# A change to a kernel

A Trainium2 kernel in Tile. Each change is traced through the code before it is run; then its result is given, and at the end why.

## The inputs

From the reference program:

~~~python
kernel_name = 'mk_conv_preact_d1_conv_nchw32_a35970'
def setup_inputs(seed: int = 0):
    np.random.seed(seed)
    _w = jnp.asarray
    def _rec_inputs():
        import jax
        import jax.numpy as jnp
        _gk = jax.random.key(seed)
        x = -0.0002928 + 1 * jax.random.normal(jax.random.fold_in(_gk, 1), (8, 32, 128, 128), jnp.float32)
        return x
    x = _rec_inputs()
    def _L0_conv_setup():
        import jax, jax.numpy as jnp
        import numpy as np
        key = jax.random.key(seed)
        k1, k2, k3 = jax.random.split(key, 3)
        x = jax.random.normal(k1, (8, 32, 128, 128), dtype=jnp.float32)
        weight = jax.random.normal(k2, (32, 32, 3, 3), dtype=jnp.float32)
        bias = jax.random.normal(k3, (32,), dtype=jnp.float32)
        return {'x': x, 'weight': weight, 'bias': bias, 'stride': 1, 'padding': 1}
    _L0_conv_all = _L0_conv_setup()
    _L0_conv_in = {k: v for k, v in _L0_conv_all.items() if k in ('weight', 'bias', )}
    del _L0_conv_all
    return {
        "x": x,
        "L0_conv_weight": _L0_conv_in["weight"],
        "L0_conv_bias": _L0_conv_in["bias"],
    }
~~~

## The kernel

This version passes the check below.

~~~python
from contextlib import ExitStack
import concourse.bass as bass
import concourse.tile as tile
from concourse import mybir
from concourse._compat import with_exitstack
F32 = mybir.dt.float32
AF = mybir.ActivationFunctionType
ALU = mybir.AluOpType
P = 128
EPS = 1e-5
FFT = 256
STATS = 8
BANK = 512
NSIGN = 8
@with_exitstack
def conv_preact_kernel(
    ctx: ExitStack,
    tc: tile.TileContext,
    x: bass.AP,
    wb: bass.AP,
    out: bass.AP,
):
    nc = tc.nc
    NPAIR, _, _, H, W = x.shape
    B = 2 * NPAIR
    C = P // 4
    LO = (FFT - 2 * H) // 4 - 1
    N = H - LO
    ROWS = 11
    NCHUNK = N // ROWS
    NSTAT = H // STATS
    cpool = ctx.enter_context(tc.tile_pool(name="const", bufs=1))
    xpool = ctx.enter_context(tc.tile_pool(name="x", bufs=1))
    spool = ctx.enter_context(tc.tile_pool(name="small", bufs=2))
    ps_conv = ctx.enter_context(tc.tile_pool(name="ps_conv", bufs=2, space=bass.MemoryType.PSUM))
    ps_stat = ctx.enter_context(tc.tile_pool(name="ps_stat", bufs=1, space=bass.MemoryType.PSUM))
    pairs = [xpool.tile([P, 2, H, W], F32, name=f"x{pair}") for pair in range(NPAIR)]
    xts = [pairs[img // 2][:, img % 2] for img in range(B)]
    wb_sb = cpool.tile([C, 9 * C + 4 * (1 + NSIGN)], F32, name="wb_sb")
    for img in range(2):
        for half in range(2):
            rows = slice(half * H // 2, (half + 1) * H // 2)
            nc.sync.dma_start(xts[img][:, rows, :], x[0, :, img, rows, :])
            if img == 0 and half == 0:
                nc.sync.dma_start(wb_sb, wb)
    for img in range(2):
        nc.sync.dma_start(xts[2 + img], x[1, :, img])
    for pair in range(2, NPAIR):
        nc.sync.dma_start(pairs[pair], x[pair])
    pair = cpool.tile([P, P // 2, 2], F32, name="pair")
    nc.gpsimd.memset(pair, 0.125)
    nc.gpsimd.affine_select(
        out=pair, in_=pair, pattern=[[-2, P // 2], [0, 2]], base=0,
        channel_multiplier=1, compare_op=ALU.is_ge, fill=0.0,
    )
    nc.gpsimd.affine_select(
        out=pair, in_=pair, pattern=[[2, P // 2], [0, 2]], base=1,
        channel_multiplier=-1, compare_op=ALU.is_ge, fill=0.0,
    )
    w_sb = cpool.tile([P, 4 * P], F32, name="w_sb")
    nc.gpsimd.memset(w_sb, 0.0)
    eps = cpool.tile([P, 1], F32, name="eps")
    nc.vector.memset(eps, EPS * FFT * FFT)
    pair2 = pair.rearrange("p a b -> p (a b)")
    avg = cpool.tile([P, P], F32, name="avg")
    nc.vector.tensor_add(avg[:, 0 : 2 * C], pair2[:, 0 : 2 * C], pair2[:, 2 * C : 4 * C])
    nc.vector.tensor_add(avg[:, 2 * C : 3 * C], avg[:, 0:C], avg[:, C : 2 * C])
    for k in (0, 1, 3):
        nc.vector.tensor_copy(avg[:, k * C : (k + 1) * C], avg[:, 2 * C : 3 * C])
    warm = cpool.tile([P, 1], F32, name="warm")
    nc.scalar.activation(warm, eps, AF.Sqrt)
    bs_sb = cpool.tile([P, 1 + NSIGN], F32, name="bs_sb")
    bias_sb, signs = bs_sb[:, 0:1], bs_sb[:, 1:]
    taps = wb_sb[:, 0 : 9 * C].rearrange("p (a b o) -> p a b o", a=3, b=3)
    w6 = w_sb.rearrange("p (dr dc r q o) -> p dr dc r q o", dr=2, dc=2, r=2, q=2)
    places = {
        0: ((0, slice(0, 1), slice(2, 3)), (1, slice(0, 2), slice(0, 2))),
        1: ((0, slice(0, 2), slice(1, 3)), (1, slice(1, 2), slice(0, 1))),
    }
    for rin in range(2):
        for cin in range(2):
            q = 2 * rin + cin
            to = slice(q * C, (q + 1) * C)
            of = 9 * C + q * (1 + NSIGN)
            nc.scalar.activation(bs_sb[to, :], wb_sb[:, of : of + 1 + NSIGN], AF.Identity)
            for dr, r, a in places[rin]:
                for dc, c, b in places[cin]:
                    nc.scalar.activation(w6[to, dr, dc, r, c, :], taps[:, a, b, :], AF.Identity)
    gs = [cpool.tile([P, N, N], F32, name=f"g{k}") for k in range(2)]
    stats = [cpool.tile([P, NSTAT, 6], F32, name=f"stats{img}") for img in range(B)]
    mvs, ps_ms, pss = {}, {}, {}
    def take_stats(img, first, last):
        for s in range(first, last):
            nc.vector.bn_stats(
                stats[img][:, s, :],
                xts[img][:, STATS * s : STATS * (s + 1), :].rearrange("p h w -> p (h w)"),
            )
    def aggregate(img):
        mv = spool.tile([P, 2], F32, tag="mv", name=f"mv{img}")
        nc.vector.bn_aggr(mv, stats[img].rearrange("p n s -> p (n s)"))
        terms = spool.tile([P, NSIGN + 1], F32, tag="terms", name=f"terms{img}")
        nc.scalar.activation(terms[:, 0:NSIGN], signs, AF.Identity, scale=mv[:, 0:1])
        nc.scalar.activation(
            terms[:, NSIGN:], mv[:, 1:2], AF.Identity, bias=eps, scale=float(FFT * FFT)
        )
        mvs[img] = terms
    def group(img):
        ps_ms[img] = ps_stat.tile([P, NSIGN + 1], F32, tag="ps_m", name=f"ps_m{img}")
        nc.tensor.matmul(ps_ms[img], avg, mvs[img], start=True, stop=True)
    def normalize(img):
        xt, g, ps_m = xts[img], gs[img % 2], ps_ms[img]
        contrasts = ps_m[:, 1:NSIGN]
        square = spool.tile([P, NSIGN - 1], F32, tag="square", name=f"square{img}")
        var = spool.tile([P, 2], F32, tag="var", name=f"var{img}")
        nc.scalar.activation(square, contrasts, AF.Square, accum_out=var[:, 0:1])
        nc.vector.tensor_copy(var[:, 1:2], ps_m[:, NSIGN:])
        std = spool.tile([P, 1], F32, tag="std", name=f"std{img}")
        nc.scalar.activation(std, var[:, 0:1], AF.Sqrt, bias=var[:, 1:2])
        rstd = spool.tile([P, 2], F32, tag="rstd", name=f"rstd{img}")
        nc.vector.reciprocal(rstd[:, 0:1], std)
        nc.scalar.activation(rstd[:, 1:2], ps_m[:, 0:1], AF.Identity, scale=rstd[:, 0:1])
        for rows in (slice(0, ROWS + 1), slice(ROWS + 1, N)):
            nc.scalar.activation(
                g[:, rows, :], xt[:, LO + rows.start : LO + rows.stop, LO:W], AF.Identity,
                bias=rstd[:, 1:2], scale=rstd[:, 0:1],
            )
    def add_bias(img):
        xt = xts[img]
        low = xt[:, N:H, :].rearrange("p h w -> p (h w)")
        nc.scalar.activation(low, low, AF.Identity, bias=bias_sb)
        right = xt[:, 0:N, N:W]
        nc.scalar.activation(right, right, AF.Identity, bias=bias_sb)
    def multiply(img, n):
        g = gs[img % 2]
        if n == 0:
            pss[img] = ps_conv.tile([P, NCHUNK, BANK], F32, tag="ps", name=f"ps{img}")
        ps = pss[img][:, n, 0 : ROWS * N].rearrange("p (r w) -> p r w", w=N)
        for k in range(4):
            dr, dc = k // 2, k % 2
            rows = min(ROWS, N - dr - n * ROWS)
            top = n * ROWS + dr
            nc.tensor.matmul(
                ps[:, 0:rows, 0 : N - dc], w_sb[:, k * P : (k + 1) * P],
                g[:, top : top + rows, dc:N],
                start=(k == 0), stop=(k == 3),
            )
    def add(img, first, last):
        part = xts[img][:, first * ROWS : last * ROWS, 0:N]
        nc.vector.scalar_tensor_tensor(
            part.rearrange("p (n r) w -> p n r w", r=ROWS),
            in0=pss[img][:, first:last, 0 : ROWS * N].rearrange("p n (r w) -> p n r w", w=N),
            scalar=bias_sb, in1=part.rearrange("p (n r) w -> p n r w", r=ROWS),
            op0=ALU.add, op1=ALU.add,
        )
    def store(img, first, last):
        nc.sync.dma_start(out[img // 2, :, img % 2, first:last, :], xts[img][:, first:last, :])
    ps_w = ps_stat.tile([P, BANK], F32, tag="ps_w", name="ps_w")
    def keep_warm(first, times):
        piece = xts[0][:, first : first + STATS, :].rearrange("p h w -> p (h w)")
        for _ in range(times):
            nc.tensor.matmul(ps_w, avg, piece, start=True, stop=True)
    keep_warm(H // 2, 2)
    take_stats(0, 0, NSTAT)
    aggregate(0)
    group(0)
    keep_warm(0, 1)
    normalize(0)
    add_bias(0)
    take_stats(1, 0, NSTAT)
    for img in range(B):
        more = img + 1 < B
        multiply(img, 0)
        multiply(img, 1)
        if more:
            aggregate(img + 1)
        if img:
            add(img - 1, 0, NCHUNK)
            if img == 2 or img == 4:
                nc.sync.dma_start(out[img // 2 - 1], pairs[img // 2 - 1])
            elif img > 4:
                store(img - 1, 0, H)
        if more:
            group(img + 1)
            normalize(img + 1)
            add_bias(img + 1)
        multiply(img, 2)
        if img + 2 < B:
            take_stats(img + 2, 0, NSTAT)
    store(B - 1, N, H)
    add(B - 1, 0, 2)
    add(B - 1, 2, NCHUNK)
    store(B - 1, 0, N)
def kernel(x, L0_conv_weight, L0_conv_bias):
    import numpy as np
    import concourse.bacc as bacc
    from concourse.bass_utils import run_bass_kernel_spmd
    x = np.asarray(x)
    B, C, H, W = x.shape
    weight = np.asarray(L0_conv_weight)
    bits = [(-1.0) ** (np.arange(4 * C) // k % 2) for k in (2 * C, C, 1)]
    signs = -np.ones((4 * C, NSIGN), x.dtype)
    for k in range(1, NSIGN):
        signs[:, k] = FFT * np.prod([b for j, b in enumerate(bits) if k >> j & 1], axis=0)
    arrays = {
        "x_dram": np.ascontiguousarray(
            x.reshape(B // 2, 2, C, H // 2, 2, W // 2, 2).transpose(0, 4, 6, 2, 1, 3, 5)
        ).reshape(B // 2, 4 * C, 2, H // 2, W // 2),
        "wb_dram": np.concatenate(
            [
                weight.transpose(1, 2, 3, 0).reshape(C, 9 * C),
                np.concatenate(
                    [np.broadcast_to(np.asarray(L0_conv_bias).reshape(C, 1), (4, C, 1)),
                     signs.reshape(4, C, NSIGN)],
                    axis=2,
                ).transpose(1, 0, 2).reshape(C, 4 * (1 + NSIGN)),
            ],
            axis=1,
        ),
    }
    nc = bacc.Bacc("TRN2", target_bir_lowering=False, num_devices=1)
    args = [
        nc.dram_tensor(name, a.shape, mybir.dt.from_np(a.dtype), kind="ExternalInput").ap()
        for name, a in arrays.items()
    ]
    shape = arrays["x_dram"].shape
    args.append(nc.dram_tensor("out_dram", shape, F32, kind="ExternalOutput").ap())
    with tile.TileContext(nc) as tc, tc.manual_schedule():
        conv_preact_kernel(tc, *args)
    r = run_bass_kernel_spmd(nc, [arrays], core_ids=[0])
    out = np.asarray(r.results[0]["out_dram"]).reshape(B // 2, 2, 2, C, 2, H // 2, W // 2)
    return np.ascontiguousarray(out.transpose(0, 4, 3, 5, 1, 6, 2)).reshape(B, C, H, W)
~~~

## The check

Each version is built for the chip and then run in the instruction-level simulator with its race detector on. The run must end, and the outputs must be finite and agree with the reference within bounds. A version can fail by a data race, a semaphore race, a deadlock, NaN or inf, wrong values, a read of memory that it has not written, or a refusal by the build. The simulator fills memory that was never written with NaN and refuses most reads of bytes that still belong to an earlier tile. Tile gives a tile its slot at its first write; tiles of one tag take their slots in the order in which the code first writes them, while other ready work may be reordered; a deadlock over slots is found when the kernel is built.

## Change 1, to the kernel above

~~~diff
--- before.py
+++ after.py
@@ -1,8 +1,5 @@
-from contextlib import ExitStack
 import concourse.bass as bass
-import concourse.tile as tile
 from concourse import mybir
-from concourse._compat import with_exitstack
 F32 = mybir.dt.float32
 AF = mybir.ActivationFunctionType
 ALU = mybir.AluOpType
@@ -12,15 +9,49 @@
 STATS = 8
 BANK = 512
 NSIGN = 8
-@with_exitstack
-def conv_preact_kernel(
-    ctx: ExitStack,
-    tc: tile.TileContext,
-    x: bass.AP,
-    wb: bass.AP,
-    out: bass.AP,
-):
-    nc = tc.nc
+LANDED = 16
+class Queues:
+    def __init__(self, nc):
+        self.nc = nc
+        self.names = {"pe": nc.tensor, "dve": nc.vector, "act": nc.scalar, "pool": nc.gpsimd, "sp": nc.sync}
+        self.sems = {}
+        self.done = {}
+        self.seen = {name: {} for name in self.names}
+        for name in self.names:
+            if name != "sp":
+                self.sems[name] = nc.alloc_semaphore(f"done_{name}")
+                self.done[name] = 0
+    def semaphore(self, name):
+        self.sems[name] = self.nc.alloc_semaphore(name)
+        self.done[name] = 0
+    def _learn(self, name, token):
+        for of, value in token.items():
+            self.seen[name][of] = max(self.seen[name].get(of, 0), value)
+    def __call__(self, name, emit, *needs, mark=False, adds=None):
+        engine, seen = self.names[name], self.seen[name]
+        waits = {}
+        for token, of in needs:
+            if seen.get(of, 0) < token[of]:
+                waits[of] = max(waits.get(of, 0), token[of])
+        for token, of in needs:
+            self._learn(name, token)
+        waits = list(waits.items())
+        for of, value in waits[:-1]:
+            engine.wait_ge(self.sems[of], value)
+        op = emit(engine)
+        if waits:
+            of, value = waits[-1]
+            op.wait_op(self.sems[of], value, "sem-ge")
+        if adds is not None:
+            of, by = adds, LANDED
+        elif mark:
+            of, by = name, 1
+        else:
+            return None
+        op.then_inc(self.sems[of], by)
+        self.done[of] += by
+        return {**seen, of: self.done[of]}, of
+def conv_preact_kernel(nc: bass.Bass, x: bass.AP, wb: bass.AP, out: bass.AP):
     NPAIR, _, _, H, W = x.shape
     B = 2 * NPAIR
     C = P // 4
@@ -29,47 +60,63 @@
     ROWS = 11
     NCHUNK = N // ROWS
     NSTAT = H // STATS
-    cpool = ctx.enter_context(tc.tile_pool(name="const", bufs=1))
-    xpool = ctx.enter_context(tc.tile_pool(name="x", bufs=1))
-    spool = ctx.enter_context(tc.tile_pool(name="small", bufs=2))
-    ps_conv = ctx.enter_context(tc.tile_pool(name="ps_conv", bufs=2, space=bass.MemoryType.PSUM))
-    ps_stat = ctx.enter_context(tc.tile_pool(name="ps_stat", bufs=1, space=bass.MemoryType.PSUM))
-    pairs = [xpool.tile([P, 2, H, W], F32, name=f"x{pair}") for pair in range(NPAIR)]
+    def sbuf(name, *shape):
+        return nc.alloc_sbuf_tensor(name, list(shape), F32).ap()
+    def psum(name, *shape):
+        return nc.alloc_psum_tensor(name, list(shape), F32).ap()
+    put = Queues(nc)
+    pairs = [sbuf(f"x{pair}", P, 2, H, W) for pair in range(NPAIR)]
     xts = [pairs[img // 2][:, img % 2] for img in range(B)]
-    wb_sb = cpool.tile([C, 9 * C + 4 * (1 + NSIGN)], F32, name="wb_sb")
+    wb_sb = sbuf("wb_sb", C, 9 * C + 4 * (1 + NSIGN))
+    loaded = {}
+    def load(to, of):
+        name = f"load{len(put.sems)}"
+        put.semaphore(name)
+        return put("sp", lambda sp: sp.dma_start(to, of), adds=name)
     for img in range(2):
+        loaded[img] = []
         for half in range(2):
             rows = slice(half * H // 2, (half + 1) * H // 2)
-            nc.sync.dma_start(xts[img][:, rows, :], x[0, :, img, rows, :])
+            loaded[img].append((rows.stop, load(xts[img][:, rows, :], x[0, :, img, rows, :])))
             if img == 0 and half == 0:
-                nc.sync.dma_start(wb_sb, wb)
+                weights_in = load(wb_sb, wb)
     for img in range(2):
-        nc.sync.dma_start(xts[2 + img], x[1, :, img])
+        loaded[2 + img] = [(H, load(xts[2 + img], x[1, :, img]))]
     for pair in range(2, NPAIR):
-        nc.sync.dma_start(pairs[pair], x[pair])
-    pair = cpool.tile([P, P // 2, 2], F32, name="pair")
-    nc.gpsimd.memset(pair, 0.125)
-    nc.gpsimd.affine_select(
-        out=pair, in_=pair, pattern=[[-2, P // 2], [0, 2]], base=0,
-        channel_multiplier=1, compare_op=ALU.is_ge, fill=0.0,
+        loaded[2 * pair] = loaded[2 * pair + 1] = [(H, load(pairs[pair], x[pair]))]
+    def rows_in(img, last):
+        return [token for k, (_, token) in enumerate(loaded[img]) if k == 0 or loaded[img][k - 1][0] < last]
+    pair = sbuf("pair", P, P // 2, 2)
+    w_sb = sbuf("w_sb", P, 4 * P)
+    eps = sbuf("eps", P, 1)
+    avg = sbuf("avg", P, P)
+    warm = sbuf("warm", P, 1)
+    pair_ok = put("pool", lambda e: e.memset(pair, 0.125), mark=True)
+    for step, base in ((-1, 0), (1, 1)):
+        pair_ok = put(
+            "pool",
+            lambda e: e.affine_select(
+                out=pair, in_=pair, pattern=[[2 * step, P // 2], [0, 2]], base=base,
+                channel_multiplier=-step, compare_op=ALU.is_ge, fill=0.0,
+            ),
+            pair_ok, mark=True,
+        )
+    w_zero = put("pool", lambda e: e.memset(w_sb, 0.0), mark=True)
+    eps_ok = put("dve", lambda e: e.memset(eps, EPS * FFT * FFT), mark=True)
+    pair2 = pair.rearrange("p a b -> p (a b)")
+    sums = put(
+        "dve", lambda e: e.tensor_add(avg[:, 0 : 2 * C], pair2[:, 0 : 2 * C], pair2[:, 2 * C : 4 * C]),
+        pair_ok, mark=True,
     )
-    nc.gpsimd.affine_select(
-        out=pair, in_=pair, pattern=[[2, P // 2], [0, 2]], base=1,
-        channel_multiplier=-1, compare_op=ALU.is_ge, fill=0.0,
+    sums = put(
+        "dve", lambda e: e.tensor_add(avg[:, 2 * C : 3 * C], avg[:, 0:C], avg[:, C : 2 * C]), sums, mark=True
     )
-    w_sb = cpool.tile([P, 4 * P], F32, name="w_sb")
-    nc.gpsimd.memset(w_sb, 0.0)
-    eps = cpool.tile([P, 1], F32, name="eps")
-    nc.vector.memset(eps, EPS * FFT * FFT)
-    pair2 = pair.rearrange("p a b -> p (a b)")
-    avg = cpool.tile([P, P], F32, name="avg")
-    nc.vector.tensor_add(avg[:, 0 : 2 * C], pair2[:, 0 : 2 * C], pair2[:, 2 * C : 4 * C])
-    nc.vector.tensor_add(avg[:, 2 * C : 3 * C], avg[:, 0:C], avg[:, C : 2 * C])
     for k in (0, 1, 3):
-        nc.vector.tensor_copy(avg[:, k * C : (k + 1) * C], avg[:, 2 * C : 3 * C])
-    warm = cpool.tile([P, 1], F32, name="warm")
-    nc.scalar.activation(warm, eps, AF.Sqrt)
-    bs_sb = cpool.tile([P, 1 + NSIGN], F32, name="bs_sb")
+        avg_ok = put(
+            "dve", lambda e: e.tensor_copy(avg[:, k * C : (k + 1) * C], avg[:, 2 * C : 3 * C]), sums, mark=True
+        )
+    put("act", lambda e: e.activation(warm, eps, AF.Sqrt), eps_ok)
+    bs_sb = sbuf("bs_sb", P, 1 + NSIGN)
     bias_sb, signs = bs_sb[:, 0:1], bs_sb[:, 1:]
     taps = wb_sb[:, 0 : 9 * C].rearrange("p (a b o) -> p a b o", a=3, b=3)
     w6 = w_sb.rearrange("p (dr dc r q o) -> p dr dc r q o", dr=2, dc=2, r=2, q=2)
@@ -77,96 +124,145 @@
         0: ((0, slice(0, 1), slice(2, 3)), (1, slice(0, 2), slice(0, 2))),
         1: ((0, slice(0, 2), slice(1, 3)), (1, slice(1, 2), slice(0, 1))),
     }
-    for rin in range(2):
-        for cin in range(2):
-            q = 2 * rin + cin
-            to = slice(q * C, (q + 1) * C)
-            of = 9 * C + q * (1 + NSIGN)
-            nc.scalar.activation(bs_sb[to, :], wb_sb[:, of : of + 1 + NSIGN], AF.Identity)
-            for dr, r, a in places[rin]:
-                for dc, c, b in places[cin]:
-                    nc.scalar.activation(w6[to, dr, dc, r, c, :], taps[:, a, b, :], AF.Identity)
-    gs = [cpool.tile([P, N, N], F32, name=f"g{k}") for k in range(2)]
-    stats = [cpool.tile([P, NSTAT, 6], F32, name=f"stats{img}") for img in range(B)]
-    mvs, ps_ms, pss = {}, {}, {}
-    def take_stats(img, first, last):
-        for s in range(first, last):
-            nc.vector.bn_stats(
-                stats[img][:, s, :],
-                xts[img][:, STATS * s : STATS * (s + 1), :].rearrange("p h w -> p (h w)"),
+    def spread(to, of):
+        return put("act", lambda e: e.activation(to, of, AF.Identity), weights_in, w_zero, mark=True)
+    for q in range(4):
+        rin, cin = q // 2, q % 2
+        to = slice(q * C, (q + 1) * C)
+        of = 9 * C + q * (1 + NSIGN)
+        bias_ok = spread(bs_sb[to, :], wb_sb[:, of : of + 1 + NSIGN])
+        for dr, r, a in places[rin]:
+            for dc, c, b in places[cin]:
+                w_ok = spread(w6[to, dr, dc, r, c, :], taps[:, a, b, :])
+    gs = [sbuf(f"g{k}", P, N, N) for k in range(2)]
+    stats = [sbuf(f"stats{img}", P, NSTAT, 6) for img in range(B)]
+    mvs = [sbuf(f"mv{k}", P, 2) for k in range(B)]
+    terms = [sbuf(f"terms{k}", P, NSIGN + 1) for k in range(B)]
+    squares = [sbuf(f"square{k}", P, NSIGN - 1) for k in range(B)]
+    variances = [sbuf(f"var{k}", P, 2) for k in range(B)]
+    stds = [sbuf(f"std{k}", P, 1) for k in range(B)]
+    rstds = [sbuf(f"rstd{k}", P, 2) for k in range(B)]
+    pss = [psum(f"ps{k}", P, NCHUNK, BANK) for k in range(2)]
+    ps_ms = psum("ps_m", P, BANK)
+    ps_w = psum("ps_w", P, BANK)
+    stats_ok, terms_ok, group_ok, means_read, normal, conv_ok, biased, added = {}, {}, {}, {}, {}, {}, {}, {}
+    warm_ok = None
+    def take_stats(img):
+        for s in range(NSTAT):
+            stats_ok[img] = put(
+                "dve",
+                lambda e: e.bn_stats(
+                    stats[img][:, s, :],
+                    xts[img][:, STATS * s : STATS * (s + 1), :].rearrange("p h w -> p (h w)"),
+                ),
+                *rows_in(img, STATS * (s + 1)), mark=s == NSTAT - 1,
             )
     def aggregate(img):
-        mv = spool.tile([P, 2], F32, tag="mv", name=f"mv{img}")
-        nc.vector.bn_aggr(mv, stats[img].rearrange("p n s -> p (n s)"))
-        terms = spool.tile([P, NSIGN + 1], F32, tag="terms", name=f"terms{img}")
-        nc.scalar.activation(terms[:, 0:NSIGN], signs, AF.Identity, scale=mv[:, 0:1])
-        nc.scalar.activation(
-            terms[:, NSIGN:], mv[:, 1:2], AF.Identity, bias=eps, scale=float(FFT * FFT)
-        )
-        mvs[img] = terms
+        mv, t = mvs[img], terms[img]
+        mv_ok = put(
+            "dve", lambda e: e.bn_aggr(mv, stats[img].rearrange("p n s -> p (n s)")), stats_ok[img], mark=True
+        )
+        put("act", lambda e: e.activation(t[:, 0:NSIGN], signs, AF.Identity, scale=mv[:, 0:1]), mv_ok, bias_ok)
+        terms_ok[img] = put(
+            "act",
+            lambda e: e.activation(t[:, NSIGN:], mv[:, 1:2], AF.Identity, bias=eps, scale=float(FFT * FFT)),
+            mark=True,
+        )
     def group(img):
-        ps_ms[img] = ps_stat.tile([P, NSIGN + 1], F32, tag="ps_m", name=f"ps_m{img}")
-        nc.tensor.matmul(ps_ms[img], avg, mvs[img], start=True, stop=True)
+        group_ok[img] = put(
+            "pe",
+            lambda e: e.matmul(ps_ms[:, 0 : NSIGN + 1], avg, terms[img], start=True, stop=True),
+            terms_ok[img], avg_ok, *means_read.get(img - 1, ()), mark=True,
+        )
     def normalize(img):
-        xt, g, ps_m = xts[img], gs[img % 2], ps_ms[img]
-        contrasts = ps_m[:, 1:NSIGN]
-        square = spool.tile([P, NSIGN - 1], F32, tag="square", name=f"square{img}")
-        var = spool.tile([P, 2], F32, tag="var", name=f"var{img}")
-        nc.scalar.activation(square, contrasts, AF.Square, accum_out=var[:, 0:1])
-        nc.vector.tensor_copy(var[:, 1:2], ps_m[:, NSIGN:])
-        std = spool.tile([P, 1], F32, tag="std", name=f"std{img}")
-        nc.scalar.activation(std, var[:, 0:1], AF.Sqrt, bias=var[:, 1:2])
-        rstd = spool.tile([P, 2], F32, tag="rstd", name=f"rstd{img}")
-        nc.vector.reciprocal(rstd[:, 0:1], std)
-        nc.scalar.activation(rstd[:, 1:2], ps_m[:, 0:1], AF.Identity, scale=rstd[:, 0:1])
+        xt, g, var, std, rstd = xts[img], gs[img % 2], variances[img], stds[img], rstds[img]
+        square_ok = put(
+            "act",
+            lambda e: e.activation(squares[img], ps_ms[:, 1:NSIGN], AF.Square, accum_out=var[:, 0:1]),
+            group_ok[img], mark=True,
+        )
+        copied = put(
+            "dve", lambda e: e.tensor_copy(var[:, 1:2], ps_ms[:, NSIGN : NSIGN + 1]), group_ok[img], mark=True
+        )
+        std_ok = put(
+            "act", lambda e: e.activation(std, var[:, 0:1], AF.Sqrt, bias=var[:, 1:2]), square_ok, copied, mark=True
+        )
+        rstd_ok = put("dve", lambda e: e.reciprocal(rstd[:, 0:1], std), std_ok, mark=True)
+        shift_ok = put(
+            "act",
+            lambda e: e.activation(rstd[:, 1:2], ps_ms[:, 0:1], AF.Identity, scale=rstd[:, 0:1]),
+            rstd_ok, mark=True,
+        )
+        means_read[img] = (copied, shift_ok)
+        normal[img] = []
         for rows in (slice(0, ROWS + 1), slice(ROWS + 1, N)):
-            nc.scalar.activation(
-                g[:, rows, :], xt[:, LO + rows.start : LO + rows.stop, LO:W], AF.Identity,
-                bias=rstd[:, 1:2], scale=rstd[:, 0:1],
+            normal[img].append(
+                put(
+                    "act",
+                    lambda e: e.activation(
+                        g[:, rows, :], xt[:, LO + rows.start : LO + rows.stop, LO:W], AF.Identity,
+                        bias=rstd[:, 1:2], scale=rstd[:, 0:1],
+                    ),
+                    shift_ok, *rows_in(img, H), *conv_ok.get(img - 2, ()), mark=True,
+                )
             )
     def add_bias(img):
         xt = xts[img]
         low = xt[:, N:H, :].rearrange("p h w -> p (h w)")
-        nc.scalar.activation(low, low, AF.Identity, bias=bias_sb)
         right = xt[:, 0:N, N:W]
-        nc.scalar.activation(right, right, AF.Identity, bias=bias_sb)
+        free = [*normal[img]] + ([warm_ok] if img == 0 else [])
+        biased[img] = [
+            put("act", lambda e: e.activation(part, part, AF.Identity, bias=bias_sb), *free, mark=True)
+            for part in (low, right)
+        ]
     def multiply(img, n):
         g = gs[img % 2]
-        if n == 0:
-            pss[img] = ps_conv.tile([P, NCHUNK, BANK], F32, tag="ps", name=f"ps{img}")
-        ps = pss[img][:, n, 0 : ROWS * N].rearrange("p (r w) -> p r w", w=N)
+        ps = pss[img % 2][:, n, 0 : ROWS * N].rearrange("p (r w) -> p r w", w=N)
         for k in range(4):
             dr, dc = k // 2, k % 2
             rows = min(ROWS, N - dr - n * ROWS)
             top = n * ROWS + dr
-            nc.tensor.matmul(
-                ps[:, 0:rows, 0 : N - dc], w_sb[:, k * P : (k + 1) * P],
-                g[:, top : top + rows, dc:N],
-                start=(k == 0), stop=(k == 3),
+            needs = [w_ok, normal[img][min(n, 1)]] + added.get(img - 2, [])
+            ok = put(
+                "pe",
+                lambda e: e.matmul(
+                    ps[:, 0:rows, 0 : N - dc], w_sb[:, k * P : (k + 1) * P],
+                    g[:, top : top + rows, dc:N],
+                    start=(k == 0), stop=(k == 3),
+                ),
+                *needs, mark=k == 3,
             )
+        conv_ok[img] = [ok]
     def add(img, first, last):
-        part = xts[img][:, first * ROWS : last * ROWS, 0:N]
-        nc.vector.scalar_tensor_tensor(
-            part.rearrange("p (n r) w -> p n r w", r=ROWS),
-            in0=pss[img][:, first:last, 0 : ROWS * N].rearrange("p n (r w) -> p n r w", w=N),
-            scalar=bias_sb, in1=part.rearrange("p (n r) w -> p n r w", r=ROWS),
-            op0=ALU.add, op1=ALU.add,
-        )
-    def store(img, first, last):
-        nc.sync.dma_start(out[img // 2, :, img % 2, first:last, :], xts[img][:, first:last, :])
-    ps_w = ps_stat.tile([P, BANK], F32, tag="ps_w", name="ps_w")
+        part = xts[img][:, first * ROWS : last * ROWS, 0:N].rearrange("p (n r) w -> p n r w", r=ROWS)
+        ps = pss[img % 2][:, first:last, 0 : ROWS * N].rearrange("p n (r w) -> p n r w", w=N)
+        ok = put(
+            "dve",
+            lambda e: e.scalar_tensor_tensor(part, in0=ps, scalar=bias_sb, in1=part, op0=ALU.add, op1=ALU.add),
+            *conv_ok[img], bias_ok, mark=True,
+        )
+        added.setdefault(img, []).append(ok)
+    put.semaphore("stored")
+    def store(to, of, *needs):
+        return put("sp", lambda sp: sp.dma_start(to, of), *needs, adds="stored")
+    def finished(*imgs):
+        return [token for img in imgs for token in (*biased[img], *added[img])]
     def keep_warm(first, times):
         piece = xts[0][:, first : first + STATS, :].rearrange("p h w -> p (h w)")
         for _ in range(times):
-            nc.tensor.matmul(ps_w, avg, piece, start=True, stop=True)
+            ok = put(
+                "pe", lambda e: e.matmul(ps_w, avg, piece, start=True, stop=True),
+                avg_ok, *rows_in(0, H), mark=True,
+            )
+        return ok
     keep_warm(H // 2, 2)
-    take_stats(0, 0, NSTAT)
+    take_stats(0)
     aggregate(0)
     group(0)
-    keep_warm(0, 1)
+    warm_ok = keep_warm(0, 1)
     normalize(0)
     add_bias(0)
-    take_stats(1, 0, NSTAT)
+    take_stats(1)
     for img in range(B):
         more = img + 1 < B
         multiply(img, 0)
@@ -176,20 +272,29 @@
         if img:
             add(img - 1, 0, NCHUNK)
             if img == 2 or img == 4:
-                nc.sync.dma_start(out[img // 2 - 1], pairs[img // 2 - 1])
+                store(out[img // 2 - 1], pairs[img // 2 - 1], *finished(img - 2, img - 1))
             elif img > 4:
-                store(img - 1, 0, H)
+                store(out[(img - 1) // 2, :, (img - 1) % 2], xts[img - 1], *finished(img - 1))
         if more:
             group(img + 1)
             normalize(img + 1)
             add_bias(img + 1)
         multiply(img, 2)
         if img + 2 < B:
-            take_stats(img + 2, 0, NSTAT)
-    store(B - 1, N, H)
+            take_stats(img + 2)
+    xt, to = xts[B - 1], out[NPAIR - 1, :, 1]
+    store(to[:, N:H, :], xt[:, N:H, :], biased[B - 1][0])
     add(B - 1, 0, 2)
     add(B - 1, 2, NCHUNK)
-    store(B - 1, 0, N)
+    stored = store(to[:, 0:N, :], xt[:, 0:N, :], biased[B - 1][1], *added[B - 1])
+    seen = {**put.seen["sp"]}
+    for of, value in stored[0].items():
+        seen[of] = max(seen.get(of, 0), value)
+    assert all(seen.get(of, 0) == done for of, done in put.done.items()), (seen, put.done)
+    nc.sync.wait_ge(put.sems["stored"], put.done["stored"])
+    numbers = sorted(sem.num for sem in put.sems.values())
+    assert numbers == list(range(numbers[0], numbers[0] + len(numbers)))
+    nc.sync.sem_clear(range(numbers[0], numbers[-1] + 1))
 def kernel(x, L0_conv_weight, L0_conv_bias):
     import numpy as np
     import concourse.bacc as bacc
@@ -224,8 +329,7 @@
     ]
     shape = arrays["x_dram"].shape
     args.append(nc.dram_tensor("out_dram", shape, F32, kind="ExternalOutput").ap())
-    with tile.TileContext(nc) as tc, tc.manual_schedule():
-        conv_preact_kernel(tc, *args)
+    conv_preact_kernel(nc, *args)
     r = run_bass_kernel_spmd(nc, [arrays], core_ids=[0])
     out = np.asarray(r.results[0]["out_dram"]).reshape(B // 2, 2, 2, C, 2, H // 2, W // 2)
     return np.ascontiguousarray(out.transpose(0, 4, 3, 5, 1, 6, 2)).reshape(B, C, H, W)
~~~

### Trace

1. The diff, hunk by hunk.
- Tile imports go. `Queues` arrives: semaphores `done_pe/dve/act/pool`, `loadN` and `stored`; tokens carry what the issuing engine has seen.
- Pools become fixed tensors; each load gets its own semaphore.
- Setup of `pair`, `w_sb`, `eps`, `avg`, `warm` is reissued through `put`.
- `spread` fills `bs_sb` and `w6`. Small tiles become one per image. PSUM holds `ps0`, `ps1` (3 banks each), `ps_m` and `ps_w` (one bank each).
- `aggregate`, `group`, `normalize`, `add_bias`, `multiply`, `add`, `store` and `keep_warm` get hand-written waits.
- The tail adds two asserts, a wait on `stored` and `sem_clear`.
- `TileContext` is removed.

2. Numbers. H=W=64, B=8, LO=(256-128)//4-1=31, N=33, NCHUNK=3, NSTAT=8. PSUM is 3+3+1+1=8 banks, all there are. SBUF per partition: 4×32 KiB for `pairs`, 2×4356 B for `gs`, about 7 KiB else, near 144 KiB of about 208.

3. Mechanism. Several waits become `wait_ge` lines plus one `wait_op` on the instruction. `_learn` merges only the tokens needed. A returned token holds `seen` plus the new count, so an engine does not know its own count unless it waited. Lambdas run at once inside `put`, so loop variables bind correctly. Nine loads have nine semaphores, each waited at 16.

4. Setup. The `pool` chain waits 1, then 2; `sums` waits pool>=3; the second add waits dve>=2; the copies wait dve>=3. `avg_ok` is dve=6, the last copy only. The three copies write disjoint columns, and the Trainium skill, "PSUM — Partial Sum Buffer", states that the ScalarE, VectorE and GpSimdE queues are strict FIFO and engine-attached increments fire on completion, so dve>=6 covers them. `spread` waits `weights_in` and pool>=4; 4×5=20 marks, `bias_ok` act=16, `w_ok` act=20. The first ACT op of `aggregate(0)` waits act>=16 before reading `signs`. `eps` was waited by `warm`.

5. Loads against stats. For image 0, `rows_in(0, last)` adds the second half when 32<last, that is from s=4 (last=40, rows 32-39). Correct. `bn_aggr` waits `stats_ok`, the mark on s=7.

6. `ps_m`, image 0. DVE counts: stats 7, `mv_ok` 8. ACT: `terms_ok` 21. PE: warm-ups 1, 2, `group(0)` 3, warm-up 4. Then:
`activation(squares[img], ps_ms[:, 1:NSIGN], AF.Square, ...), group_ok[img]` on ACT waits pe>=3.
`tensor_copy(var[:, 1:2], ps_ms[:, NSIGN : NSIGN + 1]), group_ok[img]` on DVE waits pe>=3.
Does anything order these two reads? The token `group_ok[0]` holds act=21, dve=8, pe=3; `square_ok` is act=22 and is not among the needs of `copied`. The previous DVE op is `bn_aggr`, already finished. The previous ACT op is the `terms` write, also finished. Both engines are released by the same increment and read columns 1-7 and column 8 of the one bank, all 128 partitions.

7. Is read against read harmless here? The same PSUM page states that two engines on one bank and quadrant at once raise `PSUM_COLLISION`, a ScalarE read with a VectorE read included, and disjoint columns included; readers mostly get wrong data. Tile serialized any same-bank pair of two engines within a tensor, and that wait left with `TileContext`. `std_ok` waits on both but orders only what follows them. So the pair is unordered, first at `normalize(0)` and again for images 1 to 7: a bank conflict.

8. Rest of `ps_m`. `shift_ok` reads column 0 on ACT after `rstd_ok`, which follows `std_ok`, which follows `copied`; ordered. `group(img)` waits `means_read[img-1]`=(`copied`, `shift_ok`), and `shift_ok` carries `square_ok` through `std_ok`. The overwrite is safe.

9. `var`. ACT writes column 0, DVE column 1: disjoint SBUF bytes, each written before `std` reads them.

10. `gs`. `normalize(img)` writes `gs[img%2]` after `conv_ok[img-2]`. In trip img=1, `normalize(2)` finds `conv_ok[0]` set by `multiply(0,2)` in trip 0, the last chunk. `multiply(img,0)` reads rows 0-11, written by `normal[0]` (`slice(0,12)`). Chunk 1 reads rows 11-22 and waits `normal[1]`, and PE has already learned `normal[0]`. Chunk 2 with dr=1 has rows=10, top=23, ending at 33. In bounds.

11. `pss`. `multiply(2,0)` waits `added[0]`, set in trip 1. `add(0,...)` in trip 1 waits `conv_ok[0]`, chunk 2; matmuls complete in program order, so chunks 0 and 1 are done. Meanwhile PE writes `ps1`, other banks. In the last trip `multiply(7,·)` waits `added[5]` from trip 6. k=0 with `start` writes all 11×33 values that `add` reads.

12. `xts`. `add_bias` overwrites rows 33-63 and columns 33-63, which `normalize` reads; `free` holds both `normal` tokens, which carry `stats_ok` through `mv_ok`. For image 0, `warm_ok` (pe>=4) covers the warm-up reads of rows 0-7 and 32-39. `add` writes rows and columns 0-32, overlapping the normalize read at 31-32; `conv_ok` carries `normal[img][1]`, closing that. Its region is disjoint from `low` and `right`.

13. Stores. Each in the loop waits `finished(...)`. The last two cover rows 33-63 after `biased[7][0]` and rows 0-32 after `biased[7][1]` and both adds. Trips 2, 4, 5, 6, 7 store images 0-1, 2-3, 4, 5, 6. Seven stores give 112; the only wait on `stored` is at 112, which needs every increment.

14. Tail assert. The last DVE mark is `add(7,2,3)`, the last ACT mark `biased[7][1]`, the last PE mark `multiply(7,2)`, carried by `added[7]`; pool=4 and the load counts travel through `w_ok` and `normal`. `stored[0]` holds 112. The assert is met. Whether the semaphore numbers are consecutive depends on the allocator, which is not printed.

15. `sem_clear`. It follows the SP wait at 112. The final store waited for the last marked op of ACT and DVE and through them PE; the last pool op is `w_zero`, known through `spread`. Every wait precedes such a marked op in its queue, so the clear comes after all waits. All waits name tokens issued earlier in program order, so no cycle forms.

16. Weighing. The build appears to hold, and the SBUF hazards and semaphore counts close on quoted lines. One fault stays open: the ACT `Square` and the DVE `tensor_copy` read bank `ps_m` with only `group_ok` between them and the matmul, unordered on every schedule and met at image 0, before any store or clear. The forecast is a data race in the form of a PSUM bank conflict.

Verdict before the run: it fails with a data race (chance of passing: 22 in 100).

### Result

The version failed with a data race.

~~~text
PsumBankConflict: PSUM bank conflict (core 0): Activation READ(ps_m) and the earlier DVE READ(ps_m) both use PSUM bank 6, partitions 0-31, and nothing orders them: the earlier instruction is DVE instruction #16 and engine Activation is only synchronized with DVE instructions through #15.
Prior Instruction I-109 : DVE TensorCopy wait:S[done_pe]>=3 out=[dt.float32@var0_set+1:[[2, 128], [1, 1]]] in=[dt.float32@ps_m_set+8:[[512, 128], [1, 1]]]  update:S[done_dve]++1
Current Instruction I-108 : ACT Activation wait:S[done_pe]>=3 out=[dt.float32@square0_set:[[7, 128], [1, 7]], dt.float32@var0_set:[[2, 128], [1, 1]]] in=[dt.float32@ps_m_set+1:[[512, 128], [1, 7]], 0, 1, 0] func=ActivationFunctionType.Square  update:S[done_act]++1
~~~

## Trying a fix

Steps 6 and 7 found it: I-108, the ACT `Square`, and I-109, the DVE `TensorCopy`, both wait only for `S[done_pe]>=3` and read `ps_m`, bank 6. The repair adds `square_ok` to the needs of `copied`, which orders the pair for every image.

~~~diff
--- before.py
+++ after.py
@@ -183,5 +183,5 @@
         )
         copied = put(
-            "dve", lambda e: e.tensor_copy(var[:, 1:2], ps_ms[:, NSIGN : NSIGN + 1]), group_ok[img], mark=True
+            "dve", lambda e: e.tensor_copy(var[:, 1:2], ps_ms[:, NSIGN : NSIGN + 1]), group_ok[img], square_ok, mark=True
         )
         std_ok = put(
~~~

The DVE copy now waits for the completed `Square`, at image 0 for `done_act>=22`. `Square` needs nothing from the copy, so no cycle forms, and no count changes. The third read of `ps_m` already follows through `std_ok` and `rstd_ok`, and the next `group` waits for `means_read`. The convolution banks are handed over through `conv_ok` and `added`. The remaining risk is a hidden fault in the later images or at `sem_clear`, which the run had not reached. Chance of passing: 88 in 100.

The patched version passed the check.

The run confirms the order for all eight images and shows no fault behind the first; the patched version was not run on a chip. The patch cures the fault. The kept `group_ok[img]` adds no order, since `square_ok` already carries it, but leaves DVE a second wait. Given up is the overlap of the two reads, which the fault consisted of.

## Why change 1 failed

The rule comes from the Trainium skill, "PSUM — Partial Sum Buffer": two engines must not touch one bank and quadrant at once, even when both only read and their columns are disjoint. Before the change, Tile serialized same-bank accesses of two engines within a tensor, and that protected these lines. A chip would be harmed whenever the reads overlap: the page reports `PSUM_COLLISION`, status 1004 and mostly wrong data for colliding readers (not run on a chip).

The trace in hindsight. Steps 6 and 7 decided it and hold. Step 14 left the consecutive semaphore numbers to an allocator that is not printed; the failing version got through the build, so both asserts held.

To carry over. When a Tile kernel is rewritten with hand-placed semaphores, list every TensorE, ScalarE and VectorE access to each PSUM bank and quadrant, and check that each cross-engine pair is ordered. Two reads of different columns by two engines that wait only on the same matmul are still unordered with each other.
